# A change to a kernel

A Trainium2 kernel in raw Bass. Each change is traced through the code before it is run; then its result is given, and at the end why.

## The inputs

The reference program's inputs, by name, type and shape:

~~~text
x: float32 [2, 2048, 512]
ctx_1024: float32 [2, 128, 512]
mask_Bx1x1xS2_ik0: int32 [2, 1, 1, 128]
mask_1x1xSxS2_ik0: int32 [1, 1, 2048, 128]
g_xattn: float32 [1]
g_ffn: float32 [1]
L0_xattn_Wq: float32 [512, 512]
L0_xattn_bq: float32 [512]
L0_xattn_Wk: float32 [512, 512]
L0_xattn_bk: float32 [512]
L0_xattn_Wv: float32 [512, 512]
L0_xattn_bv: float32 [512]
L0_ffn_router: float32 [512, 8]
L0_ffn_experts_gate: float32 [8, 512, 256]
L0_ffn_experts_up: float32 [8, 512, 256]
L0_ffn_experts_down: float32 [8, 256, 512]
L0_ffn_shared_gate: float32 [512, 512]
L0_ffn_shared_up: float32 [512, 512]
L0_ffn_shared_down: float32 [512, 512]
~~~

## The kernel

This version passes the check below. Parts that the changes do not touch are left out, as marked.

~~~python
from contextlib import ExitStack
import concourse.bass as bass
import numpy as np
from concourse import mybir
F32, F16 = mybir.dt.float32, mybir.dt.float16
I32, U32 = mybir.dt.int32, mybir.dt.uint32
ALU = mybir.AluOpType
ACT = mybir.ActivationFunctionType
AX = mybir.AxisListType
P = 128
B, S, E = 2, 2048, 512
T = 128
H, D = 16, 32
NX, DX, DS, TOP = 8, 256, 512, 2
TOK = B * S
NT = TOK // P
EC = E // P
HG = H // EC
REGION = TOK
SLOTS = TOK * TOP // P + NX - 1
LISTS = (NX + 1) * REGION
EPS = 1e-5
MASKED = -1e30
LOWEST = -3e38
X_SCALE = 1024.0
W_TOP = 16384.0
H_TOP = 16384.0
TINY = 2.0 ** -100
SMALL = 2.0 ** -40
LO_UP = 2048.0
EXPONENT = 0x7F800000
def build(nc, x, ctx_t, pad, sub, gates, wq_t, wk_t, wv_t, bq, bk, bv, router, w_gu, w_down, s_gu, s_down, out):
# ... lines 33 to 35 left out
    HALF = NT // B
    x1_dram = nc.dram_tensor("x1_rows", [TOK, E], F32).ap()
    xn_dram = nc.dram_tensor("normed_rows", [TOK, E], F32).ap()
    xt_dram = nc.dram_tensor("normed_transposed", [NT, P, 2 * E], F16).ap()
    list_dram = nc.dram_tensor("token_of_row", [LISTS, 1], I32).ap()
    y_dram = nc.dram_tensor("expert_rows", [SLOTS * P, E], F32).ap()
    with ExitStack() as ctx:
        def sb(name, shape, dt=F32):
            return ctx.enter_context(nc.sbuf_tensor(name, shape, dt))
        def sems(names):
            return [ctx.enter_context(nc.semaphore(n)) for n in names.split()]
        bank = [ctx.enter_context(nc.psum_tensor(f"bank{i}", [P, 512], F32)) for i in range(8)]
        CH = 2048
        EXPERT_CHUNKS, SHARED_CHUNKS = NX * EC * 2 * DX // CH, EC * 2 * DS // CH
        CHUNKS = EXPERT_CHUNKS + SHARED_CHUNKS
        XD = DX // P * E
        DOWN_CHUNKS = NX * XD // CH
        ALL_CHUNKS = CHUNKS + DOWN_CHUNKS
        weights = sb("weights", [P, ALL_CHUNKS * CH])
        gu = weights[:, :].bitcast(F16)
        DOWN_AT = CHUNKS * 2 * CH
        def raw(i):
            return weights[:, bass.ds((i + 1) * CH, CH)]
        def halves(i):
            return [gu[:, bass.ds((2 * i + k) * CH, CH)] for k in range(2)]
        def by_expert(w):
            return w.rearrange("p (x n) -> p x n", n=XD)
        def down_halves(i):
            by_half = gu[:, 2 * i * CH:2 * (i + 1) * CH].rearrange("p (x a n) -> p x a n", a=2, n=XD)
            return by_half[:, :, 0], by_half[:, :, 1]
# ... lines 66 to 68 left out
        before = sb("before", [P, P], F16)
# ... lines 70 to 76 left out
        bk_s = sb("bk_s", [P, EC])
# ... lines 78 to 94 left out
        zeros_i = sb("zeros_i", [P, LISTS // P], I32)
        seen = sb("seen", [P, NX], F16)
        prob_all = sb("prob_all", [P, NT * TOP])
        row_list = sb("row_list", [P, NT * TOP])
        row_all = sb("row_all", [P, NT * TOP], U32)
        slot_row = sb("slot_row", [P, SLOTS], I32)
        slot_expert = sb("slot_expert", [P, SLOTS], I32)
        ARENA = 21 * 1024
        arena = sb("arena", [P, ARENA])
        top = [0]
        def carve(cols):
            top[0] += cols
            assert top[0] <= ARENA, top[0]
            return arena[:, top[0] - cols:top[0]]
        wq = carve(EC * E).bitcast(F16).rearrange("p (a n) -> p a n", a=2)
        kbd = carve(B * EC * HG * T).rearrange("p (b c n) -> p b c n", b=B, c=EC)
        vaug = carve(B * H * (D + 1)).rearrange("p (b h d) -> p b h d", b=B, h=H)
        score = [carve(H * T) for _ in range(2)]
        wk_s = score[0].rearrange("p (c n) -> p c n", c=EC)
        wv_s = score[1].rearrange("p (c n) -> p c n", c=EC)
        probs_t = [carve(HG * T) for _ in range(2)]
        x_in = [carve(E) for _ in range(2)]
        xn = [carve(E) for _ in range(2)]
        last_raw = arena[:, top[0] - 4 * E:top[0]]
        x_res = [carve(E) for _ in range(2)]
        x_hi, x_lo = carve(E // 2).bitcast(F16), carve(E // 2).bitcast(F16)
        q_t = [carve(E) for _ in range(2)]
        attn = carve(E)
        x1 = [carve(E) for _ in range(2)]
        xn2 = [carve(E) for _ in range(2)]
        x2t = [carve(E).bitcast(F16) for _ in range(2)]
# ... lines 126 to 150 left out
        SD = DS // P * E
        swd = carve(3 * SD // 2).bitcast(F16).rearrange("p (a n) -> p a n", a=3)
        id_in = [carve(1).bitcast(I32) for _ in range(4)]
        xg = [carve(E) for _ in range(4)]
        g_hi = [carve(E // 2).bitcast(F16) for _ in range(2)]
        g_lo = [carve(E // 2).bitcast(F16) for _ in range(2)]
        g_act = [carve(DX) for _ in range(2)]
        g_h = [carve(DX) for _ in range(2)]
        g_h_hi = [carve(DX // 2).bitcast(F16) for _ in range(2)]
        g_h_lo = [carve(DX // 2).bitcast(F16) for _ in range(2)]
        g_top = carve(1)
        g_size = [carve(1) for _ in range(4)]
        g_scale = [carve(1) for _ in range(2)]
        g_ht = carve(DX).bitcast(F16)
        g_y = [carve(E) for _ in range(2)]
        PASS2_END = top[0]
        SCORES_END = EC * E + B * EC * HG * T + B * H * (D + 1) + 2 * H * T
        PLAN = NX * NT + 3 * NX + NX * NX + 2 * SLOTS * NX + 2 * SLOTS + NT * TOP * NX
        top[0] = SCORES_END - PLAN
        assert top[0] >= PASS2_END
        reached = carve(NX * NT)
        n_tiles, upto, ahead = carve(NX), carve(NX), carve(NX)
        below = carve(NX * NX)
        passed = carve(SLOTS * NX)
        passed_n = carve(SLOTS * NX)
        expert_f, row_sf = carve(SLOTS), carve(SLOTS)
        later = carve(NT * TOP * (NX - 1))
        row_slots = carve(NT * TOP)
        swd_raw = carve(SD)
        top[0] = PASS2_END
        f_x = [carve(E).bitcast(F16) for _ in range(2)]
        f_x1 = [carve(E) for _ in range(2)]
# ... lines 183 to 199 left out
        const_set, pool_set, peak_set, peak_moved, diag_ready, scale_set, prep_hi, prep_lo, kv_mm, kv_set, gate_set, router_hi, router_lo = sems(
            "const_set pool_set peak_set peak_moved diag_ready scale_set prep_hi prep_lo kv_mm kv_set gate_set router_hi router_lo")
# ... lines 202 to 204 left out
        s_done, max_done, shift_done, exp_done, pt_done, pt_ready, av_done, neg_done = sems(
            "s_done max_done shift_done exp_done pt_done pt_ready av_done neg_done")
# ... lines 207 to 219 left out
        def tile(J, v, lag, deep=2, span=2):
            return span * J + (v - lag), span // deep * J + (v - lag) // deep, (v - lag) % deep
        def live(n, total):
            return not isinstance(n, int) or 0 <= n < total
        def need(eng, sem, value):
            if not isinstance(value, int) or value > 0:
                eng.wait_ge(sem, value)
        def hold(eng, passed_by, *waits):
            for sem, value in waits:
                need(eng, sem, value)
            if not all(isinstance(value, int) for _, value in waits):
                eng.sem_inc(passed_by, 1)
        def pipeline(eng, body, total, lag, span=2, beside=None, inside=None, head=0, start=0):
            head = max(head, lag + 2 + span - 1) // span
            def written_out(its):
                for it in its:
                    body(it // span, it % span)
                    if beside is not None:
                        beside(it)
            written_out(range(start, head * span))
            with eng.Fori(head, total // span) as J:
                for v in range(span):
                    body(J, v)
                    if inside is not None:
                        inside(J, v)
            written_out(range(total // span * span, total + lag))
        def group(n, k, of=EC):
            return n * of + k + 1
        RANK_AT = 64
        K_BANK = 2
        LAG1, LAG2, LAG3, SPAN2 = 8, 4, 4, 4
        SPLIT_STEP = 1
# ... lines 252 to 254 left out
        def found_at(it):
            k = it - PEAK_AT
            return peak_order[sum(peak_counts[:max(k, 0)]):sum(peak_counts[:max(k + 1, 0)])]
        SPLIT_J = HEAD1 // 2
        SPREAD_IT = HEAD1 - 1
        def split_beside(it):
            k = it - NT
            return range(CHUNKS + k * SPLIT_STEP, CHUNKS + min((k + 1) * SPLIT_STEP, DOWN_CHUNKS - 1)) if k >= 0 else []
        def down_raw(i):
            return raw(i) if i < ALL_CHUNKS - 1 else last_raw
# ... lines 265 to 267 left out
        def chunk_src(i):
            if i >= CHUNKS:
                return w_down_flat[:, (i - CHUNKS) * CH:(i - CHUNKS + 1) * CH]
            n = EXPERT_CHUNKS
            return w_gu_flat[:, i * CH:(i + 1) * CH] if i < n else s_gu_flat[:, (i - n) * CH:(i - n + 1) * CH]
# ... lines 273 to 275 left out
        def _(sp):
            sp.dma_start(wq_raw, wq_t.rearrange("p c n -> p (c n)")).then_inc(wq_in, 16)
            for dst, src in ((gate_raw[:, :], gates), (bq_s[:, :], bq), (bk_s[:, :], bk), (bv_s, bv),
                             (router_s[:, :, :], router), (pad_raw[:, :, :], pad)):
                sp.dma_start(dst, src).then_inc(small_in, 16)
            sp.dma_start(ctx_s, ctx_t).then_inc(kv_in, 16)
            sp.dma_start(wk_s, wk_t).then_inc(kv_in, 16)
            def body(J, v):
                n, j, u = tile(J, v, 6)
# ... lines 285 to 304 left out
            def beside(it):
                if it == 1:
                    sp.dma_start(wv_s, wv_t).then_inc(v_in, 16)
                if it == NT + 1:
                    sp.wait_ge(xt_done, NT)
                    sp.dma_start(last_raw, chunk_src(ALL_CHUNKS - 1)).then_inc(chunk_in[-1], 16)
            pipeline(sp, body, NT, LAG1, beside=beside, head=HEAD1)
            for u in range(2):
# ... lines 313 to 319 left out
            def body2(J, v):
                s, j, u = tile(J, v, 0, 4, SPAN2)
                if live(s, SLOTS):
                    need(sp, xg_here[u], 16 * j)
                    r = sp.value_load(slot_row[0:1, bass.ds(s, 1)], min_val=0, max_val=LISTS - P)
                    sp.dma_start(id_in[u], list_dram[bass.ds(r, P), :]).then_inc(id_here[u], 16)
            def body3(J, v):
                n, j, u = tile(J, v, 0)
                if live(n, NT):
                    need(sp, fu_done, n - 1)
                    sp.dma_start(f_x[u], xt_dram[bass.ds(n, 1)].rearrange("a p d -> (a p) d")).then_inc(f_x_here[u], 16)
                n, j, u = tile(J, v, 2)
                if live(n, NT):
                    need(sp, f_out_ready, n - 1)
                    sp.dma_start(f_x1[u], x1_dram[bass.ds(j * P + u * S, P), :]).then_inc(f_x1_here[u], 16)
            def beside2(it):
                if it == 3:
                    sp.wait_ge(prep_lo, 1 + ALL_CHUNKS)
                    sp.dma_start(swd_raw, s_down.rearrange("p c n -> p (c n)")).then_inc(swd_in, 16)
                if it >= SLOTS:
                    body3((it - SLOTS) // 2, (it - SLOTS) % 2)
# ... lines 341 to 343 left out
        def _(pool):
# ... lines 345 to 356 left out
            g.affine_select(out=before[:, :], in_=ones[:, :], compare_op=ALU.is_gt, fill=0.0, base=0,
                            pattern=[[1, P]], channel_multiplier=-1).then_inc(const_set, 1)
            g.iota(expert_no[:, :], [[1, NX]], base=0, channel_multiplier=0, allow_small_or_imprecise_dtypes=True).then_inc(const_set, 1)
            g.iota(region_at[:, :], [[REGION, NX]], base=0, channel_multiplier=0, allow_small_or_imprecise_dtypes=True).then_inc(const_set, 1)
            g.iota(token_no[:, :, :], [[P, HALF], [S, B]], base=0, channel_multiplier=1).then_inc(const_set, 1)
            g.iota(step_at[:, :], [[P, NT]], base=0, channel_multiplier=0, allow_small_or_imprecise_dtypes=True).then_inc(const_set, 1)
            g.iota(slot_no[:, :], [[1, SLOTS]], base=0, channel_multiplier=0, allow_small_or_imprecise_dtypes=True).then_inc(const_set, 1)
            g.iota(upto_e[:, :, :], [[1, NX], [-1, NX]], base=0, channel_multiplier=0, allow_small_or_imprecise_dtypes=True).then_inc(const_set, 1)
            pool.wait_ge(small_in, 96)
            pool.wait_ge(const_set, 8)
# ... lines 367 to 372 left out
            def body(J, v):
                def shift(k):
                    n, j, u = tile(J, v, 3)
                    if live(n, NT):
                        pool.wait_ge(max_done, group(n, k))
                        sc = score[u].rearrange("p (h t) -> p h t", h=H)[:, k * HG:(k + 1) * HG, :]
                        mx = peaks_of[u][:, k * HG:(k + 1) * HG].unsqueeze(2).to_broadcast([P, HG, T])
                        g.tensor_tensor(sc, sc, mx, ALU.subtract).then_inc(shift_done, 1)
# ... lines 381 to 390 left out
                if live(n, NT):
                    pool.wait_ge(mask_half, n + 1)
                    g.tensor_tensor(mask_bias[u], mask_bias[u], pad_bias[:, u, :], ALU.add).then_inc(mask_set, 1)
                shift(2)
                n, j, u = tile(J, v, 5)
                if live(n, NT):
                    hold(pool, pool_passed, (ln2_mv, n + 1))
                    g.tensor_scalar(norm2[u][:, 0:1], mv2[u][:, 1:2], EPS, None, ALU.add).then_inc(ln2_eps, 1)
                    pool.wait_ge(ln2_eps, n + 1)
                    g.tensor_tensor(norm2[u][:, 1:2], norm2[u][:, 0:1], half_power[:, :], ALU.pow).then_inc(ln2_std, 1)
                n, j, u = tile(J, v, 0)
                if live(n, NT):
                    hold(pool, pool_passed, (ln1_mv, n + 1))
                    g.tensor_scalar(norm[u][:, 0:1], mv[u][:, 1:2], EPS, None, ALU.add).then_inc(ln1_eps, 1)
                    pool.wait_ge(ln1_eps, n + 1)
                    g.tensor_tensor(norm[u][:, 1:2], norm[u][:, 0:1], half_power[:, :], ALU.pow).then_inc(ln1_std, 1)
# ... lines 407 to 419 left out
            def body2(J, v):
                s, j, u = tile(J, v, 0, 4, SPAN2)
                if live(s, SLOTS):
                    hold(pool, pool_passed, (gt_done, s - 3), (id_here[u], 16 * (j + 1)))
                    g.indirect_dma_start(xg[u], None, xn_dram, bass.IndirectOffsetOnAxis(ap=id_in[u], axis=0)).then_inc(xg_here[u], 16)
            def body3(J, v):
                n, j, u = tile(J, v, 1)
                if live(n, NT):
                    need(pool, f_y_here[u], 16 * TOP * j)
                    for k in range(TOP):
                        g.tensor_copy(f_idx[u][k], row_all[:, bass.ds(n * TOP + k, 1)]).then_inc(f_idx_ready, 1)
                    hold(pool, pool_passed, (f_idx_ready, n * TOP + TOP), (f_c2_done, n - 1))
                    for k in range(TOP):
                        g.indirect_dma_start(f_y[u][k], None, y_dram, bass.IndirectOffsetOnAxis(ap=f_idx[u][k], axis=0)).then_inc(f_y_here[u], 16)
            def beside2(it):
                if it == SLOTS + 1:
                    for u in range(2):
                        pool.wait_ge(y_out[u], 16 * ((SLOTS + 1 - u) // 2))
                if it >= SLOTS:
                    body3((it - SLOTS) // 2, (it - SLOTS) % 2)
# ... lines 440 to 442 left out
        def _(act):
# ... lines 444 to 448 left out
            act.wait_ge(scale_set, 1)
            a.activation(wq[:, 0, :], wq_raw, ACT.Copy, scale=w_scale[:, 0:1]).then_inc(prep_hi, 1)
            act.wait_ge(scale_set, 2)
            a.activation(router_w[:, 0], router_s[:, :, :], ACT.Copy, scale=w_scale[:, 4:5]).then_inc(router_hi, 1)
            def body(J, v):
# ... lines 454 to 458 left out
                def take_probs(k):
                    n, j, u = tile(J, v, 4)
                    if live(n, NT):
                        act.wait_ge(pt_done, group(n, k))
                        need(act, av_done, group(n, k - 2))
                        a.activation(probs_t[k % 2], bank[4 + k % 2][:, :], ACT.Copy).then_inc(pt_ready, 1)
                def exponent(k):
                    n, j, u = tile(J, v, 3)
                    if live(n, NT):
                        act.wait_ge(shift_done, group(n, k, EC - 1))
                        sc = score[u][:, k * HG * T:(k + 1) * HG * T]
                        a.activation(sc, sc, ACT.Exp).then_inc(exp_done, 1)
# ... lines 471 to 494 left out
                if live(n, NT):
                    act.wait_ge(neg_done, n + 1)
                    for h in range(H - HG, H):
                        sc = score[u][:, h * T:(h + 1) * T]
                        last = a.activation(sc, sc, ACT.Exp, bias=peaks_neg[:, h - H + HG:h - H + HG + 1])
                    last.then_inc(exp_done, 1)
                n, j, u = tile(J, v, 2)
                if live(n, NT):
                    act.wait_ge(q_done, n + 1)
                    need(act, s_done, group(n - 2, EC - 1))
                    for c in range(EC):
                        last = a.activation(q_t[u][:, c * P:(c + 1) * P], bank[0][:, c * P:(c + 1) * P], ACT.Identity,
                                            scale=w_back[:, 0:1], bias=bq_s[:, c:c + 1])
                    last.then_inc(q_ready, 1)
            def beside(it):
                for i in found_at(it + 2):
# ... lines 511 to 523 left out
            def down_high(i):
                act.wait_ge(prep_lo, i + 1)
                act.wait_ge(chunk_in[i], 32)
                a.activation(down_halves(i)[0], by_expert(down_raw(i)), ACT.Copy, scale=w_scale[:, 2:3]).then_inc(prep_hi, 1)
            def inside(J, v):
                if v != 0:
                    return
                i = J - SPLIT_J
                act.wait_ge(prep_lo, i + 1)
                a.activation(halves(i)[0], raw(i), ACT.Copy, scale=w_scale[:, 1:2]).then_inc(prep_hi, 1)
            pipeline(act, body, NT, LAG1, beside=beside, inside=inside, head=HEAD1)
            down_high(ALL_CHUNKS - 1)
# ... lines 536 to 562 left out
            def body3(J, v):
                n, j, u = tile(J, v, 2)
                if live(n, NT):
                    act.wait_ge(f_h_ready, n + 1)
                    need(act, fd_done, n - 1)
                    a.activation(f_h_hi[u], f_h[u], ACT.Copy, scale=1.0 / LO_UP).then_inc(f_h_hi_done, 1)
                n, j, u = tile(J, v, 4)
                if live(n, NT):
                    act.wait_ge(f_out_ready, n + 1)
                    act.dma_start(out_tiles[bass.ds(j + u * HALF, 1)].rearrange("a p d -> (a p) d"), f_out[u]).then_inc(f_out_done[u], 16)
                n, j, u = tile(J, v, 1)
                if live(n, NT):
                    act.wait_ge(fu_done, n + 1)
                    need(act, f_h_ready, n - 1)
                    a.activation(f_act[u], bank[2 + u][:, :], ACT.Silu, scale=w_back[:, 1:2]).then_inc(f_act_ready, 1)
            def beside2(it):
                if it == 4:
                    act.wait_ge(scale_set, 5)
                    a.activation(swd[:, 0, :], swd_raw, ACT.Copy, scale=w_scale[:, 3:4]).then_inc(prep_hi, 1)
                if it == 6:
                    act.wait_ge(prep_hi, 2 + ALL_CHUNKS)
                    a.activation(swd[:, 2, :], swd[:, 0, :], ACT.Copy, scale=1.0 / LO_UP).then_inc(prep_hi, 1)
                if it >= SLOTS:
                    body3((it - SLOTS) // 2, (it - SLOTS) % 2)
            pipeline(act, body2, SLOTS, LAG2, SPAN2, beside=beside2)
            pipeline(act, body3, NT, LAG3, start=LAG2)
            for u in range(2):
                act.wait_ge(f_out_done[u], 16 * HALF)
        @block.vector
        def _(dve):
            d = nc.vector
            d.memset(kbd, 0.0).then_inc(kv_set, 1)
            dve.wait_ge(pool_set, 6)
            d.memset(vaug[:, :, :, D:D + 1], 1.0)
            dve.wait_ge(wq_in, 16)
            d.tensor_reduce(peak[:, 0:1], wq_raw, AX.X, ALU.max, apply_absolute_value=True)
            dve.wait_ge(small_in, 96)
            d.tensor_reduce(peak[:, 19:20], router_s[:, :, :].rearrange("p c n -> p (c n)"), AX.X, ALU.max, apply_absolute_value=True).then_inc(peak_set, 1)
            scales, scaled = [0], [0]
            SPREAD_AT = 256
            def spread_peaks(b, k):
                dve.wait_ge(peak_moved, 2 * k - 1)
                d.tensor_reduce(peak_top[:, :], bank[b][:, 0:P], AX.X, ALU.max).then_inc(scale_step, 1)
                scales[0] += 1
                dve.wait_ge(scale_step, scales[0])
                d.tensor_scalar(peak_diag[:, :], ident[:, :], peak_top[:, :], None, ALU.mult).then_inc(diag_ready, 1)
                dve.wait_ge(peak_moved, 2 * k)
# ... lines 610 to 620 left out
                back = 1.0 / W_TOP if i in (2, 3) else 1.0 / (W_TOP * X_SCALE)
                d.tensor_scalar(w_back[:, i:i + 1], w_back[:, i:i + 1], back, None, ALU.mult)
                d.tensor_scalar(w_scale[:, i:i + 1], w_scale[:, i:i + 1], W_TOP, None, ALU.mult).then_inc(scale_set, 1)
                scaled[0] += 1
                dve.wait_ge(scale_set, scaled[0])
            spread_peaks(6, 1)
            scale_of(0, 6, 0)
            scale_of(4, 6, 19)
            def query_weights():
                dve.wait_ge(router_hi, 1)
                d.scalar_tensor_tensor(router_w[:, 1], router_s[:, :, :], w_scale[:, 4:5], router_w[:, 0], ALU.mult, ALU.subtract).then_inc(router_lo, 1)
                dve.wait_ge(prep_hi, 1)
                d.scalar_tensor_tensor(wq[:, 1, :], wq_raw, w_scale[:, 0:1], wq[:, 0, :], ALU.mult, ALU.subtract).then_inc(prep_lo, 1)
            def keys_and_values():
                dve.wait_ge(small_in, 96)
                dve.wait_ge(kv_set, 1)
                for c in range(EC):
                    dve.wait_ge(kv_mm, 1)
                    for h in range(HG):
                        rows = slice(h * D, (h + 1) * D)
                        last = d.tensor_scalar(kbd[rows, :, c, h * T:(h + 1) * T], bank[K_BANK + c][rows, 0:B * T].rearrange("p (b t) -> p b t", b=B),
                                               bk_s[rows, c:c + 1], float(D) ** -0.5, ALU.add, ALU.mult)
                last.then_inc(kv_set, 1)
                dve.wait_ge(kv_mm, 2)
                for b in range(B):
                    last = d.tensor_tensor(vaug[:, b, :, 0:D], bank[6 + b][:, :].rearrange("p (h d) -> p h d", h=H),
                                           bv_s.rearrange("p (h d) -> p h d", h=H), ALU.add)
                last.then_inc(kv_set, 1)
            dve.wait_ge(gate_set, 2)
            dve.wait_ge(const_set, 11)
            dve.wait_ge(seen_zero, 1)
            def body(J, v):
                def maxima(k):
                    n, j, u = tile(J, v, 3)
                    if live(n, NT):
                        hold(dve, dve_passed, (s_done, group(n, k)), (mask_set, n + 1), (pt_done, group(n - 2, k)))
                        for h in range(HG):
                            hh = k * HG + h
                            last = d.tensor_tensor_reduce(score[u][:, hh * T:(hh + 1) * T], bank[2 + k % 2][:, h * T:(h + 1) * T],
                                                          mask_bias[u], 1.0, LOWEST, ALU.add, ALU.max, peaks_of[u][:, hh:hh + 1])
                        last.then_inc(max_done, 1)
                hs = H // 2
                def normalise(half, lag):
                    n, j, u = tile(J, v, lag)
                    if live(n, NT):
                        av = bank[6 + half][:, 0:hs * (D + 1)].rearrange("p (h d) -> p h d", h=hs)
                        inv = inv_sum[:, half * hs:(half + 1) * hs]
                        dve.wait_ge(av_done, group(n, 2 * half + 1))
                        d.reciprocal(inv, av[:, :, D]).then_inc(inv_done[half], 1)
                        dve.wait_ge(inv_done[half], n + 1)
                        d.tensor_tensor(attn[:, half * hs * D:(half + 1) * hs * D].rearrange("p (h d) -> p h d", h=hs), av[:, :, 0:D],
                                        inv.unsqueeze(2).to_broadcast([P, hs, D]), ALU.mult).then_inc(attn_done[half], 1)
                n0, j0, u0 = tile(J, v, 0)
                n5, j5, u5 = tile(J, v, 5)
                n7, j7, u7 = tile(J, v, 7)
                n8, j8, u8 = tile(J, v, 8)
                n, j, u = tile(J, v, 6)
                if live(n, NT):
                    dve.wait_ge(ln2_std, n + 1)
                    need(dve, x2t_done, n - 1)
                    need(dve, xn2_out[u], 16 * j)
                    d.tensor_scalar(xn2[u], x1[u], mv2[u][:, 0:1], norm2[u][:, 1:2], ALU.subtract, ALU.mult).then_inc(xn2_ready, 1)
                n, j, u = tile(J, v, 2)
                if live(n, NT):
                    dve.wait_ge(hi_ready, n + 1)
                    d.scalar_tensor_tensor(x_lo, bank[0][:, :], X_SCALE, x_hi, ALU.mult, ALU.subtract).then_inc(lo_ready, 1)
                maxima(0)
                if live(n8, NT):
                    dve.wait_ge(rank_done, n8 + 1)
                    if live(n7, NT):
                        dve.wait_ge(logits_done, n7 + 1)
                    d.tensor_tensor(at_row, bank[1][:, RANK_AT:RANK_AT + NX], region_at[:, :], ALU.add).then_inc(at_row_done, 1)
                    d.tensor_tensor(seen[:, :], seen[:, :], chosen[u8], ALU.add).then_inc(seen_done, 1)
                if live(n7, NT):
                    dve.wait_ge(logits_done, n7 + 1)
                    d.tensor_reduce(logit_top, bank[1][:, 0:NX], AX.X, ALU.max, negate=True).then_inc(logit_max, 1)
                    dve.wait_ge(logit_max, n7 + 1)
                    d.tensor_scalar(logit_neg, logit_top, w_back[:, 4:5], None, ALU.mult).then_inc(logit_shift, 1)
                maxima(1)
                normalise(1, 5)
                if live(n5, NT):
                    dve.wait_ge(res_here[u5], 16 * (j5 + 1))
                    dve.wait_ge(attn_done[0], n5 + 1)
                    dve.wait_ge(attn_done[1], n5 + 1)
                    need(dve, x1_out[u5], 16 * j5)
                    d.scalar_tensor_tensor(x1[u5], attn, gate[:, 0:1], x_res[u5], ALU.mult, ALU.add).then_inc(x1_ready, 1)
                maxima(2)
                if live(n5, NT):
                    dve.wait_ge(x1_ready, n5 + 1)
                    d.bn_stats(stats2[u5], x1[u5]).then_inc(ln2_stats, 1)
                maxima(EC - 1)
                if live(n7, NT):
                    hold(dve, dve_passed, (r_exp_done, n7 + 1))
                    d.max(r_top, r_exp).then_inc(r_top_done, 1)
                    d.reciprocal(r_inv, r_sum).then_inc(r_inv_done, 1)
                n, j, u = tile(J, v, 3)
                if live(n, NT):
                    dve.wait_ge(max_done, group(n, EC - 1))
                    need(dve, exp_done, group(n - 1, EC - 1))
                    d.tensor_scalar(peaks_neg, peaks_of[u][:, H - HG:H], -1.0, None, ALU.mult).then_inc(neg_done, 1)
                if live(n5, NT):
                    hold(dve, dve_passed, (ln2_stats, n5 + 1))
# ... lines 723 to 726 left out
                if live(n8, NT):
                    dve.wait_ge(at_row_done, n8 + 1)
                    d.tensor_tensor_reduce(junk[0], at_row, first[u8], 1.0, 0.0, ALU.mult, ALU.add, row_f[:, 0:1])
                    d.tensor_tensor_reduce(junk[1], at_row, second[u8], 1.0, 0.0, ALU.mult, ALU.add, row_f[:, 1:2]).then_inc(row_f_done, 1)
                if live(n7, NT):
                    dve.wait_ge(r_idx_done, n7 + 1)
# ... lines 733 to 736 left out
                    dve.wait_ge(first_done, n7 + 1)
                    d.tensor_tensor(chosen[u7], first[u7], second[u7], ALU.add).then_inc(chosen_done, 1)
                n, j, u = tile(J, v, 6)
                if live(n, NT):
# ... lines 741 to 754 left out
            def beside(it):
                def largest(i, w):
                    dve.wait_ge(chunk_in[i], 16)
                    d.tensor_reduce(peak[:, 1 + i:2 + i], w, AX.X, ALU.max, apply_absolute_value=True).then_inc(peak_step, 1)
                if it == 0:
                    query_weights()
# ... lines 761 to 764 left out
                if it == PEAK_AT + len(peak_counts) - 1:
                    dve.wait_ge(peak_step, ALL_CHUNKS)
                    d.tensor_reduce(peak[:, 16:17], peak[:, 1:1 + CHUNKS], AX.X, ALU.max)
                    d.tensor_reduce(peak[:, 17:18], peak[:, 1 + CHUNKS:1 + ALL_CHUNKS], AX.X, ALU.max).then_inc(peak_set, 1)
                if it == SPREAD_IT:
                    spread_peaks(0, 2)
# ... lines 771 to 774 left out
            def down_low(i):
                hi, lo = down_halves(i)
                dve.wait_ge(prep_hi, i + 2)
                d.scalar_tensor_tensor(lo, by_expert(down_raw(i)), w_scale[:, 2:3], hi, ALU.mult, ALU.subtract).then_inc(prep_lo, 1)
            def inside(J, v):
                if v != 1:
                    return
                i = J - SPLIT_J
                hi, lo = halves(i)
                dve.wait_ge(prep_hi, i + 2)
                d.scalar_tensor_tensor(lo, raw(i), w_scale[:, 1:2], hi, ALU.mult, ALU.subtract).then_inc(prep_lo, 1)
            pipeline(dve, body, NT, LAG1, beside=beside, inside=inside, head=HEAD1)
            d.drain().then_inc(pass1_over, 1)
            steps = [0]
            def link(ins):
                steps[0] += 1
                ins.then_inc(plan_step, 1)
                dve.wait_ge(plan_step, steps[0])
# ... lines 793 to 821 left out
            def body2(J, v):
# ... lines 823 to 840 left out
                if live(s, SLOTS):
# ... lines 842 to 844 left out
                    dve.wait_ge(g_h_ready, s + 1)
                    d.tensor_reduce(g_top, g_h[u], AX.X, ALU.max, apply_absolute_value=True).then_inc(g_top_done, 1)
                    dve.wait_ge(g_top_done, s + 1)
                    d.tensor_scalar(size, g_top, TINY, 1.0 / H_TOP, ALU.max, ALU.mult).then_inc(g_size_done, 1)
                    dve.wait_ge(g_size_done, s + 1)
                    d.reciprocal(g_scale[u], size).then_inc(g_scale_done, 1)
            def body3(J, v):
                n, j, u = tile(J, v, 2)
                if live(n, NT):
                    dve.wait_ge(f_h_hi_done, n + 1)
                    d.scalar_tensor_tensor(f_h_lo[u], f_h_hi[u], -LO_UP, f_h[u], ALU.mult, ALU.add).then_inc(f_h_lo_done, 1)
                n, j, u = tile(J, v, 3)
                if live(n, NT):
                    dve.wait_ge(f_y_here[u], 16 * TOP * (j + 1))
                    d.tensor_scalar(f_c0, f_y[u][0], prob_all[:, bass.ds(n * TOP, 1)], None, ALU.mult).then_inc(f_c0_done, 1)
                    dve.wait_ge(fd_done, n + 1)
                    dve.wait_ge(f_c0_done, n + 1)
                    d.scalar_tensor_tensor(f_c1, bank[6 + u][:, :], f_back[:, :], f_c0, ALU.mult, ALU.add).then_inc(f_c1_done, 1)
                    dve.wait_ge(f_c1_done, n + 1)
                    d.scalar_tensor_tensor(f_c2, f_y[u][1], prob_all[:, bass.ds(n * TOP + 1, 1)], f_c1, ALU.mult, ALU.add).then_inc(f_c2_done, 1)
                    dve.wait_ge(f_c2_done, n + 1)
                    dve.wait_ge(f_x1_here[u], 16 * (j + 1))
                    need(dve, f_out_done[u], 16 * j)
                    d.scalar_tensor_tensor(f_out[u], f_c2, gate[:, 1:2], f_x1[u], ALU.mult, ALU.add).then_inc(f_out_ready, 1)
                n, j, u = tile(J, v, 1)
                if live(n, NT):
                    dve.wait_ge(f_act_ready, n + 1)
                    need(dve, f_h_lo_done, n - 1)
                    d.scalar_tensor_tensor(f_h[u], bank[4 + u][:, :], h_scale[:, :], f_act[u], ALU.mult, ALU.mult).then_inc(f_h_ready, 1)
            def beside2(it):
                if it == 1:
                    dve.wait_ge(swd_in, 16)
                    d.tensor_reduce(peak[:, 18:19], swd_raw, AX.X, ALU.max, apply_absolute_value=True).then_inc(peak_set, 1)
                if it == 2:
                    spread_peaks(4, 3)
# ... lines 880 to 883 left out
                if it == 5:
                    dve.wait_ge(prep_hi, 2 + ALL_CHUNKS)
                    d.scalar_tensor_tensor(swd[:, 1, :], swd_raw, w_scale[:, 3:4], swd[:, 0, :], ALU.mult, ALU.subtract).then_inc(prep_lo, 1)
                if it >= SLOTS:
                    body3((it - SLOTS) // 2, (it - SLOTS) % 2)
# ... lines 889 to 891 left out
        def _(pe):
            t = nc.tensor
            def transposes(dst, src, count):
                for c in range(count):
                    last = t.transpose(dst[:, c * P:(c + 1) * P], src[:, c * P:(c + 1) * P],
                                       (ident16 if src.dtype == F16 else ident)[:, :])
                return last
            def split_product(dst, hi, lo, w_hi, w_lo, chunks=EC):
                for c in range(chunks):
                    rows = slice(c * P, (c + 1) * P)
                    t.matmul(dst, hi[:, rows], w_hi(c), start=(c == 0), stop=False)
                    t.matmul(dst, hi[:, rows], w_lo(c), start=False, stop=False)
                    last = t.matmul(dst, lo[:, rows], w_hi(c), start=False, stop=(c == chunks - 1))
                return last
            def turn_peaks(b, k):
                pe.wait_ge(peak_set, k)
                t.transpose(bank[b][:, 0:P], peak[:, :], ident[:, :]).then_inc(peak_moved, 1)
                pe.wait_ge(diag_ready, k)
                t.matmul(bank[b][:, 256:256 + P], ones_f[:, :], peak_diag[:, :], start=True, stop=True).then_inc(peak_moved, 1)
            pe.wait_ge(const_set, 1)
            pe.wait_ge(pool_set, 6)
            turn_peaks(6, 1)
            pe.wait_ge(kv_in, 32)
            for co in range(EC):
                for ci in range(EC):
                    last = t.matmul(bank[K_BANK + co][:, 0:B * T], wk_s[:, ci, co * P:(co + 1) * P], ctx_s[:, ci, :],
                                    start=(ci == 0), stop=(ci == EC - 1))
            last.then_inc(kv_mm, 1)
            def values():
                pe.wait_ge(v_in, 16)
                for b in range(B):
                    for ci in range(EC):
                        last = t.matmul(bank[6 + b][:, :], ctx_s[:, ci, b * T:(b + 1) * T], wv_s[:, ci, :],
                                        start=(ci == 0), stop=(ci == EC - 1))
                last.then_inc(kv_mm, 1)
            def body(J, v):
                n, j, u = tile(J, v, 2)
                if live(n, NT):
                    pe.wait_ge(xn_ready, n + 1)
                    need(pe, q_ready, n)
                    transposes(bank[0], xn[u], EC).then_inc(xt_done, 1)
                def scores(k):
                    n, j, u = tile(J, v, 3)
                    if live(n, NT):
                        pe.wait_ge(q_ready, n + 1)
                        need(pe, max_done, group(n, k - 2))
                        if it_is_first(n, k):
                            pe.wait_ge(kv_set, 2)
                        t.matmul(bank[2 + k % 2][:, :], q_t[u][:, k * P:(k + 1) * P], kbd[:, u, k, :],
                                 start=True, stop=True).then_inc(s_done, 1)
                def turn_probs(k):
                    n, j, u = tile(J, v, 4)
                    if live(n, NT):
                        pe.wait_ge(exp_done, group(n, k))
                        need(pe, pt_ready, group(n, k - 2))
                        transposes(bank[4 + k % 2], score[u][:, k * HG * T:(k + 1) * HG * T], HG).then_inc(pt_done, 1)
                def mix_values(k):
                    n, j, u = tile(J, v, 4)
                    if live(n, NT):
                        pe.wait_ge(pt_ready, group(n, k))
                        half = k // 2
                        if it_is_first(n, k):
                            pe.wait_ge(kv_set, 3)
                        need(pe, attn_done[half], n)
                        for h in range(HG):
                            at = (k % 2 * HG + h) * (D + 1)
                            last = t.matmul(bank[6 + half][:, at:at + D + 1], probs_t[k % 2][:, h * P:(h + 1) * P],
                                            vaug[:, u, k * HG + h, :], start=True, stop=True)
                        last.then_inc(av_done, 1)
                def queries(chunks):
                    n, j, u = tile(J, v, 2)
                    if live(n, NT):
                        pe.wait_ge(lo_ready, n + 1)
                        if it_is_first(n, chunks[0]):
                            pe.wait_ge(prep_lo, 1)
                        for co in chunks:
                            dst = bank[0][:, co * P:(co + 1) * P]
                            for ci in range(EC):
                                at = ci * E + co * P
                                xs = slice(ci * P, (ci + 1) * P)
                                t.matmul(dst, wq[:, 0, at:at + P], x_hi[:, xs], start=(ci == 0), stop=False)
                                t.matmul(dst, wq[:, 0, at:at + P], x_lo[:, xs], start=False, stop=False)
                                last = t.matmul(dst, wq[:, 1, at:at + P], x_hi[:, xs], start=False, stop=(ci == EC - 1))
                        if chunks[-1] == EC - 1:
                            last.then_inc(q_done, 1)
                turn_probs(0)
                turn_probs(1)
                scores(0)
                scores(1)
                mix_values(0)
                scores(2)
                mix_values(1)
                scores(3)
                turn_probs(2)
                turn_probs(3)
                n, j, u = tile(J, v, 6)
                if live(n, NT):
                    pe.wait_ge(xn2_ready, n + 1)
                    need(pe, r_exp_done, n)
                    need(pe, at_row_done, n - 1)
                    transposes(bank[1], xn2[u], EC).then_inc(x2t_done, 1)
                queries((0, 1))
                queries((2, 3))
                mix_values(2)
                mix_values(3)
                n6, j6, u6 = tile(J, v, 6)
                if live(n6, NT):
                    pe.wait_ge(x2t_ready, n6 + 1)
                n, j, u = tile(J, v, 7)
                if live(n, NT):
# ... lines 1002 to 1004 left out
                    t.matmul(ranks, before[:, :], chosen[u], start=True, stop=False)
                    t.matmul(ranks, ones[:, :], seen[:, :], start=False, stop=True).then_inc(rank_done, 1)
                if live(n6, NT):
                    if it_is_first(n6, 0):
                        pe.wait_ge(router_lo, 1)
                    last = split_product(bank[1][:, 0:NX], x2t[u6][:, 0:E], x2t[u6][:, E:2 * E],
                                         lambda c: router_w[:, 0, c, :], lambda c: router_w[:, 1, c, :])
                    last.then_inc(logits_done, 1)
            def it_is_first(n, k):
                return isinstance(n, int) and n == 0 and k == 0
            def beside(it):
                if it == 2:
                    values()
                if it == SPREAD_IT:
                    pe.wait_ge(q_ready, it - 1)
                    turn_peaks(0, 2)
                    pe.wait_ge(scale_set, 4)
            pipeline(pe, body, NT, LAG1, beside=beside, head=HEAD1)
            pe.wait_ge(seen_done, NT)
            pe.wait_ge(q_ready, NT)
            t.matmul(bank[0][:, 0:NX], ones[:, :], seen[:, :], start=True, stop=True).then_inc(counts_done, 1)
            t.drain().then_inc(pass1_over, 1)
            pe.wait_ge(pass1_over, 5)
            pe.wait_ge(prep_lo, 1 + CHUNKS)
            pe.wait_ge(plan_ready, 2)
            def body2(J, v):
# ... lines 1031 to 1052 left out
                if live(s, SLOTS):
# ... lines 1054 to 1056 left out
                    if isinstance(s, int) and s == 0:
                        pe.wait_ge(prep_lo, 1 + ALL_CHUNKS)
                    split_product(bank[6 + u][:, :], g_ht[:, 0:DX], g_ht[:, DX:2 * DX],
                                  lambda c: gu[:, bass.ds(e * (2 * XD) + (DOWN_AT + c * E), E)],
                                  lambda c: gu[:, bass.ds(e * (2 * XD) + (DOWN_AT + XD + c * E), E)], DX // P).then_inc(gd_done, 1)
            def shared(c, part, half, dc):
                at = (2 * c + part) * DS + dc * P
                return gu[:, bass.ds((2 * (EXPERT_CHUNKS + at // CH) + half) * CH + at % CH, P)]
            def body3(J, v):
                n, j, u = tile(J, v, 1)
                if live(n, NT):
                    pe.wait_ge(f_x_here[u], 16 * (j + 1))
                    need(pe, f_h_ready, n - 1)
                    for part in range(2):
                        for dc in range(DS // P):
                            dst = bank[2 + 2 * part + u][:, dc * P:(dc + 1) * P]
                            for c in range(EC):
                                x_hi_c, x_lo_c = f_x[u][:, c * P:(c + 1) * P], f_x[u][:, E + c * P:E + (c + 1) * P]
                                t.matmul(dst, shared(c, part, 0, dc), x_hi_c, start=(c == 0), stop=False)
                                t.matmul(dst, shared(c, part, 0, dc), x_lo_c, start=False, stop=False)
                                last = t.matmul(dst, shared(c, part, 1, dc), x_hi_c, start=False, stop=(c == EC - 1))
                    last.then_inc(fu_done, 1)
                n, j, u = tile(J, v, 2)
                if live(n, NT):
                    pe.wait_ge(f_h_lo_done, n + 1)
                    need(pe, f_out_ready, n - 1)
                    for c in range(DS // P):
                        hi, lo = f_h_hi[u][:, c * P:(c + 1) * P], f_h_lo[u][:, c * P:(c + 1) * P]
                        w_hi, w_lo, w_small = (swd[:, k, c * E:(c + 1) * E] for k in range(3))
                        t.matmul(bank[6 + u][:, :], hi, w_hi, start=(c == 0), stop=False)
                        t.matmul(bank[6 + u][:, :], hi, w_lo, start=False, stop=False)
                        last = t.matmul(bank[6 + u][:, :], lo, w_small, start=False, stop=(c == DS // P - 1))
                    last.then_inc(fd_done, 1)
            def beside2(it):
                if it == 2:
                    turn_peaks(4, 3)
                if it == SLOTS + 1:
                    pe.wait_ge(g_h_ready, SLOTS)
                if it == SLOTS + 2:
                    pe.wait_ge(g_ht_ready, SLOTS)
                if it == SLOTS + 3:
                    pe.wait_ge(g_y_ready, SLOTS)
                    pe.wait_ge(prep_lo, 2 + ALL_CHUNKS)
                    pe.wait_ge(prep_hi, 3 + ALL_CHUNKS)
                if it >= SLOTS:
                    body3((it - SLOTS) // 2, (it - SLOTS) % 2)
            pipeline(pe, body2, SLOTS, LAG2, SPAN2, beside=beside2)
            pipeline(pe, body3, NT, LAG3, start=LAG2)
def kernel(**inputs):
    import concourse.bacc as bacc
    from concourse.bass_utils import run_bass_kernel_spmd
    got = {k: np.asarray(v) for k, v in inputs.items()}
    def rows(w, *lead):
        w = w.reshape(*w.shape[:-2], w.shape[-2] // P, P, w.shape[-1])
        return np.ascontiguousarray(np.moveaxis(w, -2, 0))
    def cols(b):
        return np.ascontiguousarray(b.reshape(EC, P).T)
    gate_up = np.concatenate([got["L0_ffn_experts_gate"], got["L0_ffn_experts_up"]], axis=-1)
    shared_gate_up = np.concatenate([got["L0_ffn_shared_gate"], got["L0_ffn_shared_up"]], axis=-1)
    arrays = {
        "x": got["x"],
        "ctx_t": rows(got["ctx_1024"].reshape(B * T, E).T),
        "pad": np.broadcast_to(got["mask_Bx1x1xS2_ik0"].reshape(1, B, T), (P, B, T)),
        "sub": got["mask_1x1xSxS2_ik0"],
        "gates": np.broadcast_to(np.concatenate([got["g_xattn"], got["g_ffn"]]).reshape(1, 2), (P, 2)),
        "wq_t": rows(got["L0_xattn_Wq"].T),
        "wk_t": rows(got["L0_xattn_Wk"].T),
        "wv_t": rows(got["L0_xattn_Wv"].T),
        "bq": cols(got["L0_xattn_bq"]),
        "bk": cols(got["L0_xattn_bk"]),
        "bv": np.broadcast_to(got["L0_xattn_bv"].reshape(1, E), (P, E)),
        "router": rows(got["L0_ffn_router"]),
        "w_gu": rows(gate_up),
        "w_down": rows(got["L0_ffn_experts_down"]),
        "s_gu": rows(shared_gate_up),
        "s_down": rows(got["L0_ffn_shared_down"]),
    }
    arrays = {f"in_{k}": np.ascontiguousarray(v) for k, v in arrays.items()}
    nc = bacc.Bacc("TRN2", target_bir_lowering=False, num_devices=1)
    args = [nc.dram_tensor(k, v.shape, mybir.dt.from_np(v.dtype), kind="ExternalInput").ap() for k, v in arrays.items()]
    out = nc.dram_tensor("out", (B, S, E), F32, kind="ExternalOutput").ap()
    build(nc, *args, out)
    r = run_bass_kernel_spmd(nc, [arrays], core_ids=[0])
    return r.results[0]["out"]
~~~

## The check

Each version is built for the chip and then run in the instruction-level simulator with its race detector on. The run must end, and the outputs must be finite and agree with the reference within bounds. A version can fail by a data race, a semaphore race, a deadlock, NaN or inf, wrong values, a read of memory that it has not written, or a refusal by the build. The simulator fills memory that was never written with NaN and refuses most reads of bytes that still belong to an earlier tile. The race detector takes semaphore waits and drains, with what follows from them, as order. Queue order serves between TensorE's matmuls and transposes, except in the row-tile case below; on another engine it does not order a compute instruction's write after an earlier compute instruction's read, whatever the distance. It also counts as data races, when nothing orders them, two engines on one PSUM bank and 32-partition quadrant, reads included; two matmuls from different row tiles of one tiling mode into one bank and quadrant; and two Pool instructions in which different Q7 cores both read or both write the same 16 partitions, the cores being counted from each operand's start partition. A wait on an engine's compute instruction covers its earlier compute instructions. Most reads of SBUF or PSUM bytes last written under another tensor's name are refused, padding included.

## Change 1, to the kernel above

~~~diff
--- before.py
+++ after.py
@@ -107,7 +107,8 @@
             assert top[0] <= ARENA, top[0]
             return arena[:, top[0] - cols:top[0]]
         wq = carve(EC * E).bitcast(F16).rearrange("p (a n) -> p a n", a=2)
-        kbd = carve(B * EC * HG * T).rearrange("p (b c n) -> p b c n", b=B, c=EC)
+        k_t = carve(B * EC * T).rearrange("p (c b t) -> p c b t", b=B, c=EC)
+        carve((HG - 1) * B * EC * T)
         vaug = carve(B * H * (D + 1)).rearrange("p (b h d) -> p b h d", b=B, h=H)
         score = [carve(H * T) for _ in range(2)]
         wk_s = score[0].rearrange("p (c n) -> p c n", c=EC)
@@ -164,7 +165,7 @@
         g_ht = carve(DX).bitcast(F16)
         g_y = [carve(E) for _ in range(2)]
         PASS2_END = top[0]
-        SCORES_END = EC * E + B * EC * HG * T + B * H * (D + 1) + 2 * H * T
+        SCORES_END = EC * E + HG * B * EC * T + B * H * (D + 1) + 2 * H * T
         PLAN = NX * NT + 3 * NX + NX * NX + 2 * SLOTS * NX + 2 * SLOTS + NT * TOP * NX
         top[0] = SCORES_END - PLAN
         assert top[0] >= PASS2_END
@@ -591,7 +592,6 @@
         @block.vector
         def _(dve):
             d = nc.vector
-            d.memset(kbd, 0.0).then_inc(kv_set, 1)
             dve.wait_ge(pool_set, 6)
             d.memset(vaug[:, :, :, D:D + 1], 1.0)
             dve.wait_ge(wq_in, 16)
@@ -633,13 +633,10 @@
                 d.scalar_tensor_tensor(wq[:, 1, :], wq_raw, w_scale[:, 0:1], wq[:, 0, :], ALU.mult, ALU.subtract).then_inc(prep_lo, 1)
             def keys_and_values():
                 dve.wait_ge(small_in, 96)
-                dve.wait_ge(kv_set, 1)
+                dve.wait_ge(kv_mm, 1)
                 for c in range(EC):
-                    dve.wait_ge(kv_mm, 1)
-                    for h in range(HG):
-                        rows = slice(h * D, (h + 1) * D)
-                        last = d.tensor_scalar(kbd[rows, :, c, h * T:(h + 1) * T], bank[K_BANK + c][rows, 0:B * T].rearrange("p (b t) -> p b t", b=B),
-                                               bk_s[rows, c:c + 1], float(D) ** -0.5, ALU.add, ALU.mult)
+                    last = d.tensor_scalar(k_t[:, c], bank[K_BANK + c][:, 0:B * T].rearrange("p (b t) -> p b t", b=B),
+                                           bk_s[:, c:c + 1], float(D) ** -0.5, ALU.add, ALU.mult)
                 last.then_inc(kv_set, 1)
                 dve.wait_ge(kv_mm, 2)
                 for b in range(B):
@@ -936,9 +933,12 @@
                         pe.wait_ge(q_ready, n + 1)
                         need(pe, max_done, group(n, k - 2))
                         if it_is_first(n, k):
-                            pe.wait_ge(kv_set, 2)
-                        t.matmul(bank[2 + k % 2][:, :], q_t[u][:, k * P:(k + 1) * P], kbd[:, u, k, :],
-                                 start=True, stop=True).then_inc(s_done, 1)
+                            pe.wait_ge(kv_set, 1)
+                        for h in range(HG):
+                            rows = slice(h * D, (h + 1) * D)
+                            last = t.matmul(bank[2 + k % 2][:, h * T:(h + 1) * T], q_t[u][rows, k * P:(k + 1) * P], k_t[rows, k, u, :],
+                                            start=True, stop=True)
+                        last.then_inc(s_done, 1)
                 def turn_probs(k):
                     n, j, u = tile(J, v, 4)
                     if live(n, NT):
@@ -951,7 +951,7 @@
                         pe.wait_ge(pt_ready, group(n, k))
                         half = k // 2
                         if it_is_first(n, k):
-                            pe.wait_ge(kv_set, 3)
+                            pe.wait_ge(kv_set, 2)
                         need(pe, attn_done[half], n)
                         for h in range(HG):
                             at = (k % 2 * HG + h) * (D + 1)
@@ -1094,10 +1094,10 @@
                     pe.wait_ge(g_h_ready, SLOTS)
                 if it == SLOTS + 2:
                     pe.wait_ge(g_ht_ready, SLOTS)
+                    pe.wait_ge(prep_lo, 2 + ALL_CHUNKS)
+                    pe.wait_ge(prep_hi, 3 + ALL_CHUNKS)
                 if it == SLOTS + 3:
                     pe.wait_ge(g_y_ready, SLOTS)
-                    pe.wait_ge(prep_lo, 2 + ALL_CHUNKS)
-                    pe.wait_ge(prep_hi, 3 + ALL_CHUNKS)
                 if it >= SLOTS:
                     body3((it - SLOTS) // 2, (it - SLOTS) % 2)
             pipeline(pe, body2, SLOTS, LAG2, SPAN2, beside=beside2)
~~~

### Trace

1. The diff, hunk by hunk.
 - Arena: `kbd` (block diagonal, [P, B, EC, HG*T]) becomes `k_t` [P, EC, B, T], plus an unnamed `carve((HG - 1) * B * EC * T)`.
 - `SCORES_END`: the same product, reordered.
 - Vector: `d.memset(kbd, 0.0).then_inc(kv_set, 1)` is removed.
 - Vector, `keys_and_values`: `wait_ge(kv_set, 1)` becomes `wait_ge(kv_mm, 1)`; sixteen 32-row writes become four 128-row writes into `k_t[:, c]` from banks 2 to 5, columns 0:256.
 - TensorE, `scores(k)`: waits kv_set 1. One K=128, N=512 matmul becomes four K=32, N=128 matmuls into `bank[2 + k % 2]`, with `s_done` on the last.
 - TensorE, `mix_values`: waits kv_set 2 in place of 3.
 - TensorE, `beside2`: the `prep_lo` and `prep_hi` waits move from it == SLOTS + 3 to SLOTS + 2.

2. Arena size. The old `kbd` took 2*4*4*128 = 4096 columns. The new pair takes 2*4*128 = 1024 plus 3*1024 = 3072, again 4096. `vaug` and every later carve keep their offsets. `SCORES_END` evaluates to the same number, so `PLAN` lands where it did. The layout is unchanged in bytes.

3. Who writes `k_t` before its first read? For c = 0..3, `k_t[:, c]` has shape [128, 2, 128], and the source `bank[K_BANK + c][:, 0:B * T]` rearranged has the same shape. The scalar `bk_s[:, c:c + 1]` is [128, 1]. One tensor input comes from PSUM and the output goes to SBUF, which VectorE may do. Together the four writes cover all 1024 columns and 128 partitions. The filler is read by no printed line, and the missing zeroing is harmless because `k_t` has no off-diagonal blocks.

4. Semaphore counts. Old `kv_set`: memset 1, keys 2, values 3. New: keys 1, values 2. `scores` waits 1 at n = 0, k = 0, and `mix_values` waits 2. Both increments come from VectorE in order. `kv_mm` reaches 1 after the key products and 2 after `values()`, and the Vector waits are 1 then 2. The `vaug` ones column is an earlier Vector instruction, so the wait on a later one covers it. Printed waits on `kv_set` all moved together; nothing printed waits for 3.

5. Is the arithmetic of a score still right? For k = 1, h = 2: `rows` is 64:96, stationary `q_t[u][64:96, 128:256]` is [32, 128] and moving `k_t[64:96, 1, u, :]` is [32, 128]. The result fills columns 256:384 of bank 3 for head 6. The old block diagonal gave head 6 the same rows and columns. Batch index u matches `tile` with n even or odd. Starts 0, 32, 64 and 96 agree on both operands, which is what the Trainium skill page "TensorE: Matmul & The Clock Gate" asks of tile positions. Values and operand legality raise no objection.

6. Accumulation bits: each head matmul has `start=True` and writes a disjoint column range with no later accumulation. By the page "PSUM — Partial Sum Buffer", `first_mm` clears bits across the bank and not data. Head 0's finished values at columns 0:128 survive head 1's start.

7. Which part of the array does each of these matmuls use? The contraction rows are the operand partitions. At n = 0, k = 0:
 - h = 0: partitions 0:32, row tile 0, output bank 2, columns 0:128, partitions 0:128.
 - h = 1: partitions 32:64, row tile 32, output bank 2, columns 128:256, partitions 0:128.
 - h = 2: partitions 64:96, row tile 64, bank 2, columns 256:384.
 - h = 3: partitions 96:128, row tile 96, bank 2, columns 384:512.
 M is 128, so each writes all four quadrants of bank 2. All share one tiling shape and differ in row tile.

8. Does anything order these four? The loop contains no wait, and only h = 3 carries `then_inc(s_done, 1)`. Queue order is the only candidate. The check accepts it between TensorE's matmuls and transposes, except between different row tiles of one tiling mode that write one bank and quadrant. The Trainium skill, in the tiling part of the TensorE page, says matmuls in distinct row groups run concurrently with starts about 4 ns apart. Its PSUM page says two TensorE writes from different row tiles of one tiling mode into one bank and quadrant raise the collision error, disjoint columns being no protection since each bank is one RAM. In-order completion does not prevent overlap. The suspicion stands: h = 0 and h = 1 conflict in bank 2 on quadrants 0 to 3.

9. Repetition through the run. k = 1 does this in bank 3, k = 2 in bank 2 after `max_done` reaches 1, k = 3 in bank 3. A middle trip, n = 16, behaves alike, as does n = 31. `need(pe, max_done, group(n, k - 2))` orders the group against Vector readers only, and stands before the group, not inside it. Bank 2 between groups is protected from `maxima` by `s_done` on the last matmul. The conflict is inside every group.

10. Do the original matmuls offer the same pattern? `mix_values`, `queries` and `turn_probs` all use 128 contraction partitions, one full row span, so distinct row tiles never arise there. The pattern is new with this change.

11. Moved waits in `beside2`. SLOTS = 4096*2/128 + 7 = 71, so the waits now sit at it = 73. The last `prep_lo` increment comes from Vector at it 5 and the last `prep_hi` from ScalarE at it 6. TensorE does its `turn_peaks(4, 3)` at it 2, far earlier. At it 73 the TensorE work those engines need for it 5 and 6 has been issued, so no cycle forms. First use of `swd` by the fd matmuls is at body3 lag 2; n = 0 comes at it 75, still after the waits. The left-out parts of `body2` and `beside2` are not visible, and the finding does not rest on them.

12. Weighing. Sizes, counts, shapes, values and the moved waits hold. The new score loop puts four row tiles into one bank and the same quadrants with nothing between them, on every schedule, starting at the first scored tile. No printed line offers an earlier fault. The forecast is a PSUM bank conflict reported as a data race, first between h = 0 and h = 1 of `scores(0)` for n = 0.

Verdict before the run: it fails with a data race (chance of passing: 4 in 100).

### Result

The version failed with a data race.

~~~text
PsumBankConflict: PSUM bank conflict (core 0): PE WRITE(bank2) and the earlier PE WRITE(bank2) both use PSUM bank 2, partitions 0-31, and nothing orders them: the earlier instruction is PE instruction #83 and engine PE is only synchronized with PE instructions through #70. PSUM collision: two Tensor Engine matmuls from different row tiles (stationary operands at SBUF partitions 0 and 32, tiling mode 32x128) write the same PSUM bank quadrant (partitions 0-127 and 0-127) without ordering. The PE array runs different row tiles of one tiling mode concurrently; on trn2 this is NRT error 1004 (PSUM_COLLISION) at 4 or more fp32 columns per matmul and silently wrong sums at 1-2 columns.
Prior Instruction I-4520 :  PE Matmult wait:S[kv_set]>=1 out=[dt.float32@bank2_set:[[512, 128], [1, 128]]] in=[dt.float32@arena_set+2048:[[21504, 32], [1, 128]], dt.float32@arena_set+15904:[[21504, 32], [1, 128]]] start_tensor_calc=True stop_tensor_calc=True tile_size=(32, 128) tile_position=(0, 0) 
Current Instruction I-4521 :  PE Matmult out=[dt.float32@bank2_set+128:[[512, 128], [1, 128]]] in=[dt.float32@arena_set+690176:[[21504, 32], [1, 128]], dt.float32@arena_set+704032:[[21504, 32], [1, 128]]] start_tensor_calc=True stop_tensor_calc=True tile_size=(32, 128) tile_position=(32, 0) 
~~~

## Trying a fix

Step 8 found it: I-4520 (h = 0, `tile_position=(0, 0)`) and I-4521 (h = 1, `tile_position=(32, 0)`) are its unordered pair in bank 2. A repair must order each head after the previous one; a `t.drain()` inside the loop does so for every k, without new counts.

~~~diff
--- before.py
+++ after.py
@@ -937,4 +937,6 @@
                         for h in range(HG):
                             rows = slice(h * D, (h + 1) * D)
+                            if h > 0:
+                                t.drain()
                             last = t.matmul(bank[2 + k % 2][:, h * T:(h + 1) * T], q_t[u][rows, k * P:(k + 1) * P], k_t[rows, k, u, :],
                                             start=True, stop=True)
~~~

Three drains stand between the four row tiles, so no two are in flight together in one bank. Between groups, alternate banks and the `max_done` waits already give order. No semaphore count or arena column changes, and a drain waits only for matmuls already issued, so no cycle forms. What remains is whether a drain without an increment counts as order between TensorE instructions, and whether the first fault hid another one. Chance of passing: 84 in 100.

The patched version passed the check.

The pass confirms that the drains order the row tiles for the check, a plain `t.drain()` included; the patched version was not run on a chip. The patch cures the fault and keeps the compact `k_t`. It gives up the overlap of the four heads' matmuls within a group. Ordering the heads is one repair and not the only one, as the text before the run has it: a separate bank for each row tile would also keep them apart. No other printed loop needs the same repair. The moved waits passed only together with the rest.

## Why change 1 failed

The deciding rule, in the check's text and the PSUM page, is that TensorE queue order does not order writes from different row tiles of one tiling mode into one bank and quadrant. Before the change one full-height matmul per k wrote the bank, so no two row tiles met there. A chip would be harmed: the PSUM page gives error 1004 from 4 fp32 columns, and each matmul here has 128.

The trace in hindsight. The forecast before the first run was right, and steps 7 and 8 decided it.

Step 11 is false where it says of the fd matmuls "n = 0 comes at it 75". `body3` receives it - SLOTS, and with lag 2 n = it - 71 - 2, so n = 0 comes at it 73. The moved waits still precede it, since `beside2` waits before calling `body3` in that trip. Step 9 is too narrow where it says that the `max_done` wait orders the group "against Vector readers only": those readers waited on `s_done`, so the wait also orders the group after the earlier group's matmuls in the same bank. It orders nothing inside the group, as the step says.

The patched version leaves the `k_t` layout, the `kv_set` counts and the moved waits as the change made them. Its pass therefore supports what steps 2 to 6 and 11 concluded about them, for the simulator only. Step 11 noted left-out lines without resting the finding on them.

To carry over. When one full-height matmul is split by contraction rows into several, list the row tile and the PSUM bank and quadrants of each piece. Pieces from different row tiles of one tiling mode need separate banks or quadrants, or a semaphore wait or a drain between them, even with disjoint columns.
